# A change to a kernel

A Trainium2 kernel in raw Bass. Each change is traced through the code before it is run; then its result is given, and at the end why.

## The inputs

From the reference program:

~~~python
kernel_name = 'mk_lm_tower_d1_tok_ids256_r4_664faf'
~~~

The reference program's inputs, by name, type and shape:

~~~text
x: int32 [2, 2048]
L0_tok_emb_2: float32 [125000, 64]
L0_tok_emb_3: float32 [125000, 64]
L0_tok_emb_4: float32 [125000, 64]
L0_attn_Wk1: float32 [64, 64]
L0_attn_bk1: float32 [64]
L0_attn_Wk2: float32 [64, 64]
L0_attn_bk2: float32 [64]
L0_attn_Wq1: float32 [64, 64]
L0_attn_bq1: float32 [64]
L0_attn_Wq2: float32 [64, 64]
L0_attn_bq2: float32 [64]
L0_attn_Wv: float32 [64, 64]
L0_attn_bv: float32 [64]
L0_attn_ln_w: float32 [64]
L0_attn_ln_b: float32 [64]
L0_attn_Wo: float32 [64, 64]
L0_attn_bo: float32 [64]
L0_ffn_w1s: float32 [255, 64]
L0_ffn_b1s: float32 [255]
L0_ffn_w2s: float32 [255, 64, 64]
L0_ffn_b2s: float32 [255, 64]
~~~

## The kernel

This version passes the check below. Parts that the changes do not touch are left out, as marked.

~~~python
from contextlib import ExitStack
import concourse.bass as bass
from concourse import mybir
F32 = mybir.dt.float32
BF16 = mybir.dt.bfloat16
I32 = mybir.dt.int32
ALU = mybir.AluOpType
ACT = mybir.ActivationFunctionType
AXX = mybir.AxisListType.X
P = 128
B, T, D = 2, 2048, 64
K = 64
# ... lines 13 to 15 left out
NT = B * T // P
TB = T // P
GT = 4
NG = NT // GT
GN = GT * P
NODES = 255
LEVELS = 8
PAR = 64
NW = 9
GW = 32
MEAN, DEV, TOKEN = D + GW // 2, D + GW // 2 + 1, D + GW // 2 + 2
# ... lines 27 to 35 stand in the diff
NBLK = 170
COLUMNS = [("ID", P), ("MASK", P), ("IOTA", P), ("FREQ", 1), ("OFF", 1), ("ROUND", 1), ("EPS", NG // B * 3 * GT), ("W1", P), ("W2", P),
           ("WV", D), ("WO", D), ("TREE", NODES), ("B1", 1), ("B2K", 1), ("B2Q", 1), ("LNW", 1), ("LNB", 1), ("SEL", 5 * P), ("TOKEN", NT)]
C = {}
C_ALL = 0
for _name, _n in COLUMNS:
    C[_name] = C_ALL
    C_ALL += _n
class Chain:
    def __init__(self, eng, sem):
        self.eng, self.sem, self.n = eng, sem, 0
    def put(self, ins):
        self.n += 1
        ins.then_inc(self.sem, 1)
    def settle(self):
        self.eng.wait_ge(self.sem, self.n)
def build(nc, x, emb2, emb3, emb4, small, nodes, out):
    with ExitStack() as ctx:
        def sb(name, shape, dt=F32):
            return ctx.enter_context(nc.sbuf_tensor(name, shape, dt))
# ... lines 56 to 59 left out
        def sems(names):
            return [sem(n) for n in names.split()]
        tp = psum("tp", [P, 512])
        mm = psum("mm", [P, 2, 512])
        vr = psum("vr", [P, 2, GT, D])
# ... lines 65 to 67 left out
        cw = sb("cw", [P, C_ALL])
        def const(name, rows=P, n=None):
            return cw[0:rows, C[name]:C[name] + (n or dict(COLUMNS)[name])]
        ident, mask, iota = const("ID"), const("MASK"), const("IOTA")
        tri64 = sb("tri64", [P, P], BF16)
        ones64 = sb("ones64", [P, P], BF16)
        onesb = sb("onesb", [P, P], BF16)
        iotab = sb("iotab", [1, PAR], BF16)
        sel = sb("sel", [P, 5, P], BF16)
        lw = sb("lw", [D + 1, D + 1])
        wo_s = sb("wo_s", [D + 1, D])
        xi = sb("xi", [NT, 3 + P], I32)
        xf = sb("xf", [NT, 3 + P])
        hs = sb("hs", [NT, 3, P])
        hq = sb("hq", [NT, 3, P])
        idx = sb("idx", [P, 3, NT], I32)
        emb = sb("emb", [P, NT, 3, D])
# ... lines 85 to 88 left out
        ri = sb("ri", [P, 3 * GT], I32)
        xln = sb("xln", [P, 2, GT, D])
        h2 = sb("h2", [P, NT, D])
# ... lines 92 to 104 left out
        pay = sb("pay", [P, NT, PW])
        path, pscore = (scratch[:, n * 2 * GN:(n + 1) * 2 * GN].rearrange("p (t w) -> p t w", t=GT) for n in (3, 4))
        lg = sb("lg", [P, GT, NW])
        la = sb("la", [P, 2, GT, NW])
        gw = sb("gw", [P, 2, GT, NW])
        gr = sb("gr", [P, GT, NW])
        one = sb("one", [P, NT, PAR], BF16)
# ... lines 112 to 126 stand in the diff
        yTs = sb("yTs", [D, 4 * P])
# ... lines 128 to 147 stand in the diff
        d_hash, p_hash, d_idx, d_lw, p_lw, d_wo, d_ones = sems("d_hash p_hash d_idx d_lw p_lw d_wo d_ones")
# ... lines 149 to 162 stand in the diff
            return slice(t * P, (t + 1) * P)
        def tiles(g):
            return slice(g * GT, (g + 1) * GT)
        ids = x.rearrange("b t -> (b t)")
        gps = [tree[:].rearrange("p a b -> p (a b)"), mm[:].rearrange("p a b -> p (a b)")]
        gtp = sc[:].rearrange("p a b -> p (a b)").bitcast(BF16)[:, 0:P]
        yT = vr[0:D].rearrange("p a b c -> p (a b c)")
        yps = ws[:, 0]
        rows_out = out.rearrange("b t d -> (b t) d")
        block = ctx.enter_context(nc.Block())
        @block.sync
        def _(sp):
            rows = ids.rearrange("(n p) -> n p", p=P)
            sp.dma_start(xi[0:NT, 3:3 + P], rows).then_inc(s_ids, 16)
# ... lines 177 to 193 stand in the diff
            page = slots[0:OV0].rearrange("(q a) d -> q a d", q=P)
            for c in range(PAR // CH):
# ... lines 196 to 211 stand in the diff
                    for j, table in enumerate((emb2, emb3, emb4)):
                        pool.indirect_dma_start(emb[:, t, j, :], None, table,
                                                bass.IndirectOffsetOnAxis(idx[:, j, t:t + 1], 0)).then_inc(g_emb[g], 16)
            def scatter(g):
                pool.wait_ge(d_slot, g + 1)
                pool.wait_ge(d_pay, g + 1)
                for t in range(g * GT, (g + 1) * GT):
                    pool.indirect_dma_start(slots, bass.IndirectOffsetOnAxis(idx1[:, t:t + 1], 0), pay[:, t, :], None,
                                            bounds_check=SLOTS - 1, oob_is_err=False).then_inc(g_scat[g], 16)
            pool.wait_ge(d_idx, 1)
            AHEAD = NG
            for g in range(NG + AHEAD):
# ... lines 224 to 249 stand in the diff
            act.wait_ge(d_ones, 1)
            def encode(g):
                act.wait_ge(p_xT, g + 1)
                act.copy(xT[0:D, g % 2, :], tp[0:D, :]).then_inc(a_xT, 1)
                act.wait_ge(p_hid, g + 1)
                act.activation(hid[:], mm[:, 0, :], ACT.Gelu, bias=const("B1")).then_inc(a_hid, 1)
            def turn_nrm(g):
                act.wait_ge(p_nT, g + 1)
                act.copy(nT[0:D, :], tp[0:D, :]).then_inc(a_nT, 1)
            def phases(g):
                act.wait_ge(p_v, g + 1)
                act.copy(vs[:, g % 2], vr[:, 0]).then_inc(a_v, 1)
# ... lines 262 to 271 left out
            def turn_xf(g):
                act.wait_ge(p_fT, g + 1)
                act.copy(fT[0:D, :], tp[0:D, :]).then_inc(a_fT, 1)
            def features(g):
# ... lines 276 to 278 left out
                act.copy(kft[:], mm[:, 1, :].rearrange("p (t f) -> p t f", t=GT)).then_inc(a_kft, 1)
            def weights(g):
                act.wait_ge(d_walk, g + 1)
# ... lines 282 to 295 left out
            def turn_weights(q):
                act.wait_ge(p_gt, q + 1)
                act.copy(gT[:, q % 2, :], gtp).then_inc(a_gt, 1)
            def turn_pages(q):
                act.wait_ge(p_x, q + 1)
                if q >= 2:
                    act.wait_ge(d_z, 4 * q - 4)
                xT4 = tp[0:D, :].rearrange("p (a b) -> p a b", a=4)
                act.copy(x1[0:D, q % 2], xT4)
                act.copy(x1[D:P, q % 2], xT4)
                act.copy(xb[0:D, q % 2], xT4).then_inc(a_x, 1)
            def results(q):
                act.wait_ge(p_mm, q + 1)
                if q:
                    act.wait_ge(p_y, q)
                act.copy(yTs[:], yT).then_inc(a_y, 1)
            turn_weights(0)
            turn_pages(0)
            for q in range(PAR // 4 + 1):
                if q + 1 < PAR // 4:
                    turn_weights(q + 1)
# ... lines 317 to 328 stand in the diff
            pe.wait_ge(s_ident, 16)
            pe.wait_ge(d_hash, 1)
            for j in range(3):
                last = pe.transpose(tp[:, j * NT:(j + 1) * NT], hs[:, j, :], ident[0:NT, 0:NT])
            last.then_inc(p_hash, 1)
            pe.wait_ge(d_lw, 1)
            pe.matmul(ws[0:D + 1, 0, 0, :], lw[:], const("WO", D + 1), start=True, stop=True).then_inc(p_lw, 1)
            def increments(g):
# ... lines 337 to 342 left out
                for t in range(GT):
                    last = pe.matmul(ws[:, 1, t, :], kft[:, t, :], vs[:, g % 2, t, :], start=True, stop=True)
                last.then_inc(p_st, 1)
            def attend(g):
                pe.wait_ge(d_mask, g + 1)
                pe.wait_ge(a_v, min(g + 2, NG))
                for t in range(GT):
                    n = g * GT + t
                    first = n % TB == 0
                    last = pe.matmul(vr[:, 1, t, :], pt[:, t, :], vs[:, g % 2, t, :], start=True, stop=first)
                    if not first:
                        pe.wait_ge(d_state, n)
                        last = pe.matmul(vr[:, 1, t, :], feat[:, g % 2, 1, tile(t)], st[:, n % (2 * GT), :],
                                         start=False, stop=True)
                last.then_inc(p_retr, 1)
            def turn_x(g):
# ... lines 359 to 363 left out
                for t in range(GT):
                    last = pe.transpose(tp[0:D, tile(t)], xln[:, g % 2, t, :], ident)
                last.then_inc(p_xT, 1)
            def hidden(g):
                pe.wait_ge(a_xT, g + 1)
                if g >= 5:
                    pe.wait_ge(d_rank, g - 4)
                pe.matmul(mm[:, 0, :], const("W1", D), xT[0:D, g % 2, :], start=True, stop=True).then_inc(p_hid, 1)
            def turn_nrm(g):
                pe.wait_ge(d_nrm, g + 1)
                pe.wait_ge(a_xT, min(g + 3, NG))
                for t in range(GT):
                    last = pe.transpose(tp[0:D, tile(t)], nrm[:, t, :], ident)
                last.then_inc(p_nT, 1)
            def phases(g):
                for t in range(GT):
                    last = pe.matmul(vr[:, 0, t, :], xT[:, g % 2, tile(t)], wv, start=True, stop=True)
                last.then_inc(p_v, 1)
                pe.wait_ge(a_hid, g + 1)
                pe.matmul(mm[:, 1, :], const("W2", D), hid[0:D, :], start=True, stop=True).then_inc(p_phk, 1)
                pe.matmul(mm[:, 0, :], cw[D:P, C["W2"]:C["W2"] + P], hid[D:P, :], start=True, stop=True).then_inc(p_phq, 1)
            def project(g):
                pe.wait_ge(a_nT, g + 1)
                pe.wait_ge(d_state, min(GT * (g + 2), NT - 1))
                for t in range(GT):
                    last = pe.matmul(ws[:, 0, t, :], nT[:, tile(t)], wo_s[:], start=True, stop=True)
                last.then_inc(p_wo, 1)
            def turn_xf(g):
                pe.wait_ge(d_xf, g + 1)
                pe.wait_ge(a_nT, min(g + 2, NG))
                for t in range(GT):
                    last = pe.transpose(tp[0:D, tile(t)], pay[:, g * GT + t, 0:D], ident)
                last.then_inc(p_fT, 1)
            def ranks(g):
                pe.wait_ge(d_one, g + 1)
# ... lines 399 to 404 stand in the diff
                    if g:
                        parts.append((ones64[:], lsum[:]))
                    for n, (a, b) in enumerate(parts):
                        last = pe.matmul(mm[:, 0, t * PAR:(t + 1) * PAR], a, b, start=(n == 0), stop=(n == len(parts) - 1))
                last.then_inc(p_rank, 1)
            def scores(g):
                pe.wait_ge(a_sin, g + 1)
                for t in range(GT):
                    last = pe.transpose(mm[:, 1, tile(t)], feat[:, g % 2, 0, tile(t)], ident)
                last.then_inc(p_kft, 1)
                if g:
                    pe.wait_ge(d_mask, g)
                for t in range(GT):
                    last = pe.matmul(sc[:, t, :], feat[:, g % 2, 0, tile(t)], feat[:, g % 2, 1, tile(t)], start=True, stop=True)
                last.then_inc(p_sc, 1)
            def node_scores(g):
                pe.wait_ge(a_fT, g + 1)
                if g:
                    pe.wait_ge(d_read, g)
                for t in range(GT):
                    last = pe.matmul(tree[:, t, 0:NODES], fT[:, tile(t)], wtree, start=True, stop=True)
                last.then_inc(p_tree, 1)
            pe.wait_ge(s_small, 16)
            for k in range(NG + 4):
# ... lines 429 to 439 left out
                    attend(k - 1)
                if 0 <= k - 2 < NG:
                    project(k - 2)
                if 0 <= k - 3 < NG:
                    turn_xf(k - 3)
                if 0 <= k - 4 < NG:
# ... lines 446 to 458 stand in the diff
                    pe.wait_ge(a_gt, q)
                pe.wait_ge(d_parts, 4 * q // CH + 1)
                c = 4 * q % CH * GW
                pe.transpose(gtp, parts[:, 4 * q // CH % 2, c:c + 4 * GW], identb).then_inc(p_gt, 1)
            def turn_pages(q):
                if q:
                    pe.wait_ge(a_x, q)
                pe.wait_ge(s_xs, 16 * (4 * q // CH + 1))
                for n in range(4):
                    last = pe.transpose(tp[0:D, tile(n)], xs[:, 4 * q + n, 0:D], ident)
                last.then_inc(p_x, 1)
            def spread(n):
                pe.wait_ge(a_gt, n // 4 + 1)
                if n > 1:
                    pe.wait_ge(d_z, n - 1)
                u = slice(n % 4 * GW, (n % 4 + 1) * GW)
                for c in range(5):
                    last = pe.matmul(gps[n % 2][:, tile(c)], sel[u, c, :], gT[u, n // 4 % 2, :], start=True, stop=True)
                last.then_inc(p_g, 1)
            def node_products(q, part):
                z, last = zT[:, q % 2], None
                blocks = [(0, W01 + (q >> 3), 0, 4), (1, W23 + (q >> 1), 0, 4), (2, W45 + 2 * q, 0, 2), (2, W45 + 2 * q + 1, 2, 2)]
                blocks += [(c, blk + 4 * q + t, t, 1) for c, blk in ((3, W7), (4, W6)) for t in range(4)]
                for n in ((0, 4), (1, 5), (2, 3, 6), (7, 8, 9, 10, 11))[part]:
                    c, blk, page, count = blocks[n]
                    rows = P if c < 4 else D + NW
                    cols = slice(page * P, (page + count) * P)
                    last = pe.matmul(yT[:, cols], wf[0:rows, blk, :], z[0:rows, c, cols], start=(c == 0), stop=(n == 11))
                if part == 3:
                    last.then_inc(p_mm, 1)
            def turn_back(q):
                if q:
                    pe.wait_ge(d_y, q)
                for t in range(4):
                    last = pe.transpose(yps[:, t, :], yTs[:, tile(t)], ident[0:D, 0:D])
                last.then_inc(p_y, 1)
            pe.wait_ge(s_wf, 64)
            pe.wait_ge(d_pg, 1)
# ... lines 497 to 499 left out
            for n in range(PAR + 5):
# ... lines 501 to 504 left out
                if n + 1 < PAR:
                    spread(n + 1)
                if n % 4 == 0 and q >= 2:
                    pe.wait_ge(a_y, q - 1)
                    turn_back(q - 2)
                if 4 <= n < PAR + 4:
# ... lines 511 to 532 stand in the diff
            ch = Chain(dve, dv)
            put, settle = ch.put, ch.settle
            put(dve.memset(xi[0:1, 0:3], 0))
            settle()
            dve.wait_ge(s_ids, 32)
            put(dve.tensor_copy(xf[:], xi[:]))
            settle()
            h = hs
            put(dve.scalar_tensor_tensor(out=h[:, 0, :], in0=xf[:, 2:2 + P], scalar=float(PRIME), in1=xf[:, 3:3 + P],
                                         op0=ALU.mult, op1=ALU.add))
            settle()
            put(dve.scalar_tensor_tensor(out=h[:, 1, :], in0=xf[:, 1:1 + P], scalar=float(PRIME ** 2), in1=h[:, 0, :],
                                         op0=ALU.mult, op1=ALU.add))
            settle()
            put(dve.scalar_tensor_tensor(out=h[:, 2, :], in0=xf[:, 0:P], scalar=float(PRIME ** 3), in1=h[:, 1, :],
                                         op0=ALU.mult, op1=ALU.add))
            settle()
            put(dve.tensor_scalar(hq[:], h[:], 1.0 / VOCAB, ROUND, ALU.mult, ALU.add))
            settle()
            put(dve.tensor_scalar(hq[:], hq[:], ROUND, float(VOCAB), ALU.subtract, ALU.mult))
            settle()
            put(dve.tensor_tensor(h[:], h[:], hq[:], ALU.subtract))
            settle()
            put(dve.tensor_scalar(hq[:], h[:], 0.0, float(VOCAB), ALU.is_lt, ALU.mult))
            settle()
            dve.tensor_tensor(h[:], h[:], hq[:], ALU.add).then_inc(d_hash, 1)
            dve.wait_ge(p_hash, 1)
            dve.tensor_copy(idx[:], tp[:, 0:3 * NT].rearrange("p (j t) -> p j t", j=3)).then_inc(d_idx, 1)
# ... lines 561 to 563 left out
            put(dve.memset(onesb[:], 1.0))
            put(dve.memset(ones64[:], float(PAR)))
            put(dve.memset(onesf[:], 1.0))
            put(dve.memset(lsum[:], 0.0))
            dve.wait_ge(s_small, 16)
            dve.wait_ge(s_ident, 16)
            put(dve.tensor_scalar(lw[:], cw[0:D + 1, 0:D + 1], const("LNW", D + 1), None, ALU.mult))
            settle()
            dve.tensor_copy(lw[:, D:D + 1], const("LNB", D + 1)).then_inc(d_lw, 1)
            put(dve.tensor_tensor(rtmp[:].rearrange("p a b -> p (a b)")[:, 0:P], mask, ident, ALU.subtract))
            put(dve.tensor_copy(iotab[:], iota[0:1, 0:PAR]))
            put(dve.tensor_copy(sel[:].rearrange("p a b -> p (a b)"), const("SEL")))
            settle()
            put(dve.tensor_scalar(tri64[:], rtmp[:].rearrange("p a b -> p (a b)")[:, 0:P], float(PAR), None, ALU.mult))
            dve.wait_ge(p_lw, 1)
            dve.tensor_copy(wo_s[:], ws[0:D + 1, 0, 0, :]).then_inc(d_wo, 1)
            def embed(g):
                t0, par = g * GT, g % 2
                dve.wait_ge(g_emb[g], 16 * 3 * GT)
# ... lines 583 to 589 left out
            def residual(g):
                dve.wait_ge(p_wo, g + 1)
                dve.tensor_tensor(h2[:, tiles(g), :], h2[:, tiles(g), :], ws[:, 0], ALU.add).then_inc(d_res, 1)
            def causal(g):
                dve.wait_ge(p_sc, g + 1)
                dve.tensor_tensor(pt[:], sc[:], bc_mid(mask, [P, GT, P]), ALU.mult).then_inc(d_mask, 1)
            def state(g):
                dve.wait_ge(p_st, g + 1)
                for t in range(GT):
# ... lines 599 to 602 left out
                    if n % TB == 0:
                        ins = dve.tensor_copy(new, ws[:, 1, t, :])
                    else:
                        dve.wait_ge(d_state, n)
                        ins = dve.tensor_tensor(new, ws[:, 1, t, :], old, ALU.add)
                    ins.then_inc(d_state, 1)
            def split(g):
# ... lines 610 to 619 left out
                dve.tensor_tensor(p3, gr[:], p2, ALU.subtract).then_inc(d_pay, 1)
            def layernorms(a, r, f):
# ... lines 622 to 663 left out
                    put(dve.tensor_copy(pay[:, tiles(f), TOKEN], cw[:, C["TOKEN"] + f * GT:C["TOKEN"] + (f + 1) * GT]))
                for n, src, dst, done in sorted(jobs, key=lambda q: q[0]):
                    if n == 1 and r:
                        dve.wait_ge(p_nT, r)
                    for t in range(GT):
                        c = n * GT + t
                        ins = dve.tensor_scalar(dst[:, t, :], src[:, t, :], mv[:, c, 0:1], ry[:, c:c + 1], ALU.subtract, ALU.mult)
                        if t < GT - 1:
                            put(ins)
                        else:
                            ins.then_inc(done, 1)
            def keep(g):
                dve.wait_ge(d_xln, g + 1)
                put(dve.scalar_tensor_tensor(out=h2[:, tiles(g), :], in0=tsum[:, g % 2], scalar=0.25, in1=xln[:, g % 2],
                                             op0=ALU.mult, op1=ALU.add))
            def descend(level):
# ... lines 680 to 685 left out
                else:
                    here = path[:, :, w - 1:2 * w - 1]
                    put(dve.scalar_tensor_tensor(out=kids[:, :, :, 1], in0=sc_l, scalar=0.0, in1=here,
                                                 op0=ALU.is_gt, op1=ALU.mult))
                    settle()
                    put(dve.tensor_tensor(kids[:, :, :, 0], here, kids[:, :, :, 1], ALU.subtract))
                settle()
            def reduce_phase(g):
# ... lines 694 to 696 left out
                dve.scalar_tensor_tensor(out=pr[:], in0=pn[:], scalar=-ROUND, in1=pu[:], op0=ALU.add,
                                         op1=ALU.subtract).then_inc(d_phase, 1)
            def walk(g):
# ... lines 700 to 704 left out
                dve.tensor_copy(one[:, tiles(g), :], path[:, :, PAR - 1:2 * PAR - 1]).then_inc(d_one, 1)
                descend(6)
                dve.tensor_tensor(pscore[:, :, 1:NODES], tree[:, :, 1:NODES], path[:, :, 1:NODES], ALU.mult).then_inc(d_read, 1)
                dve.wait_ge(d_read, g + 1)
                for level in range(1, 7):
                    w = 1 << level
                    col = 8 if level == 6 else level
                    put(dve.tensor_reduce(lg[:, :, col], pscore[:, :, w - 1:2 * w - 1], AXX, ALU.add))
                put(dve.tensor_reduce(lg[:, :, 6:8], pscore[:, :, 127:255].rearrange("p t (j s) -> p t s j", s=2), AXX, ALU.add))
# ... lines 714 to 716 left out
                dve.scalar_tensor_tensor(out=la[:, g % 2], in0=lg[:], scalar=-1.0, in1=lg[:],
                                         op0=ALU.mult, op1=ALU.max).then_inc(d_walk, 1)
            def place(g):
                t0 = g * GT
                dve.wait_ge(p_rank, g + 1)
                dve.wait_ge(d_one, g + 1)
                dve.tensor_tensor(rtmp[:], mm[:, 0, 0:GT * PAR].rearrange("p (t w) -> p t w", t=GT), one[:, tiles(g), :],
# ... lines 724 to 738 stand in the diff
                    reduce_phase(k - 1)
                if 0 <= k - 3 < NG:
                    residual(k - 3)
                if 0 <= k - 5 < NG:
                    place(k - 5)
                if k - 3 < NG:
                    layernorms(k, k - 2, k - 3)
# ... lines 746 to 748 left out
                    causal(k - 1)
                    state(k - 1)
                if 0 <= k - 5 < NG:
                    split(k - 5)
                if 0 <= k - 4 < NG:
                    walk(k - 4)
                if k + 1 < NG:
# ... lines 756 to 798 stand in the diff
                dve.tensor_tensor(z[:, 4, :], w[:, 4, :], xc, ALU.mult).then_inc(d_z, 1)
            def tokens(dst, tmp, src):
                settle()
                put(dve.tensor_scalar(tmp, src, 0.0, float(FAR + 1), ALU.is_equal, ALU.mult))
                settle()
                put(dve.scalar_tensor_tensor(out=dst, in0=src, scalar=-1.0, in1=tmp, op0=ALU.add, op1=ALU.add))
            def finish(q):
                dve.wait_ge(p_y, q + 1)
                for t in range(4):
                    n = 4 * q + t
                    put(dve.scalar_tensor_tensor(out=ys[:, n, :], in0=xs[:, n, 0:D], scalar=xs[:, n, DEV:DEV + 1],
                                                 in1=yps[:, t, :], op0=ALU.mult, op1=ALU.add))
                settle()
                four = slice(4 * q, 4 * q + 4)
                dve.tensor_tensor(ys[:, four, :], ys[:, four, :], xs[:, four, MEAN:MEAN + 1].to_broadcast([P, 4, D]),
                                  ALU.add).then_inc(d_y, 1)
            def gather_parts(c):
                dve.wait_ge(s_xs, 16 * (c + 1))
                tokens(roi[:, c * CH:(c + 1) * CH], rot[:], xs[:, c * CH:(c + 1) * CH, TOKEN])
                if c >= 2:
                    dve.wait_ge(p_gt, CH // 4 * (c - 1))
                dve.tensor_copy(parts[:, c % 2].rearrange("p (a w) -> p a w", w=GW),
                                xs[:, c * CH:(c + 1) * CH, D:MEAN].bitcast(BF16)).then_inc(d_parts, 1)
            put(dve.memset(xb[D:P], 1.0))
            settle()
            gather_parts(0)
            for n in range(PAR + 2):
# ... lines 826 to 828 left out
                if n < PAR:
                    dve.wait_ge(p_g, n + 1)
                    dve.wait_ge(a_x, q + 1)
                    if n % 4 == 0 and q >= 2:
                        dve.wait_ge(p_mm, q - 1)
                    products(n, q % 2, n % 4, x1[:, q % 2, n % 4, :], xb[:, q % 2, n % 4, :])
# ... lines 835 to 861 stand in the diff
    r = np.arange(P)
    a[:, C["ID"]:C["ID"] + P] = r[:, None] == r[None]
    a[:, C["MASK"]:C["MASK"] + P] = r[:, None] <= r[None]
    a[:, C["IOTA"]:C["IOTA"] + P] = r[None]
    a[:, C["FREQ"]] = 2.0 ** (r % K // 16) / 2
    a[:, C["ROUND"]] = ROUND
    a[:, C["OFF"]] = np.where(r < K, 0.25, 0.0)
# ... lines 869 to 871 left out
    a[:, C["EPS"]:C["EPS"] + 3 * TB] = eps.reshape(P, 3 * TB)
    sel = a[:, C["SEL"]:C["SEL"] + 5 * P].reshape(P, 5, P)
    for row in range(P):
        if row % GW < 3 * NW:
            n = row % GW % NW
            if n < 8:
                sel[row, n // 2, n % 2 * D:(n % 2 + 1) * D] = 1.0
            else:
                sel[row, 4, 0:D] = 1.0
            sel[row, 4, D + n] = 1.0
    a[:, C["SEL"]:C["SEL"] + 5 * P] = sel.reshape(P, 5 * P)
    a[:, C["TOKEN"]:C["TOKEN"] + NT] = 1 + r[:, None] + P * np.arange(NT)
    a[:D, C["W1"]:C["W1"] + D], a[:D, C["W1"] + D:C["W1"] + P] = w["Wk1"], w["Wq1"]
    for n in range(2):
        a[:D, C["W2"] + n * K:C["W2"] + (n + 1) * K] = w["Wk2"]
        a[D:, C["W2"] + n * K:C["W2"] + (n + 1) * K] = w["Wq2"]
        a[n * K:(n + 1) * K, C["B2K"]] = w["bk2"]
        a[n * K:(n + 1) * K, C["B2Q"]] = w["bq2"]
    a[:D, C["B1"]], a[D:, C["B1"]] = w["bk1"], w["bq1"]
    a[:D, C["WV"]:C["WV"] + D], a[D, C["WV"]:C["WV"] + D] = w["Wv"], w["bv"]
    a[:D, C["WO"]:C["WO"] + D], a[D, C["WO"]:C["WO"] + D] = w["Wo"], w["bo"]
    a[:D, C["TREE"]:C["TREE"] + NODES], a[D, C["TREE"]:C["TREE"] + NODES] = w["w1s"].T, w["b1s"]
    a[:D, C["LNW"]], a[D, C["LNW"]] = w["ln_w"], 1.0
    a[:D, C["LNB"]], a[D, C["LNB"]] = w["ln_b"], 1.0
    return a
def lay_out_nodes(np, w2s, b2s):
    a = np.zeros((P, NBLK, D), np.float32)
    for c0, upper, count in ((W01, 0, 2), (W23, 2, 8), (W45, 4, 32)):
# ... lines 900 to 903 left out
    a[:D, W7:W7 + PAR] = w2s[127 + 2 * p].transpose(1, 0, 2)
    a[D:, W7:W7 + PAR] = w2s[128 + 2 * p].transpose(1, 0, 2)
    a[:D, W6:W6 + PAR] = w2s[63 + p].transpose(1, 0, 2)
    for level in range(6):
        a[D + level, W6:W6 + PAR] = b2s[(1 << level) - 1 + (p >> (6 - level))]
    a[D + 6, W6:W6 + PAR] = b2s[127 + 2 * p]
# ... lines 910 to 928 left out
~~~

## The check

Each version is built for the chip and then run in the instruction-level simulator with its race detector on. The run must end, and the outputs must be finite and agree with the reference within bounds. A version can fail by a data race, a semaphore race, a deadlock, NaN or inf, wrong values, a read of memory that it has not written, or a refusal by the build. The simulator fills memory that was never written with NaN and refuses most reads of bytes that still belong to an earlier tile.

## Change 1, to the kernel above

~~~diff
--- before.py
+++ after.py
@@ -27,9 +27,10 @@
 PW = D + GW // 2 + 4
 CH = 8
 OVP = 32
-SLOTS = (PAR + OVP) * P
+SLOTS = PAR * NT * P
 OV0 = PAR * P
 FAR = 1 << 16
+BEYOND = 1 << 20
 TWO_PI = 6.283185
 ROUND = 12582912.0
 W01, W23, W45, W7, W6 = 0, 2, 10, 42, 106
@@ -112,15 +113,17 @@
         lsum = sb("lsum", [P, PAR], BF16)
         lpart = sb("lpart", [P, PAR], BF16)
         rtmp = sb("rtmp", [P, GT, PAR])
-        row0 = sb("row0", [P, NT])
-        far = sb("far", [P, GT])
+        row0 = sb("row0", [P, GT])
         idx1 = sb("idx1", [P, NT], I32)
         wf = sb("wf", [P, NBLK, D])
         xs = emb[:].rearrange("p t j d -> p (t j d)")[:, 0:PAR * PW].rearrange("p (a w) -> p a w", w=PW)
         xov = sb("xov", [P, OVP, PW])
         parts = sb("parts", [P, 2, CH * GW], BF16)
-        xo1 = sb("xo1", [P, 2, D])
-        go1 = sb("go1", [P, GW], BF16)
+        xo4 = sb("xo4", [P, 4, PW])
+        xq = sb("xq", [P, 4, 2, D])
+        gq = sb("gq", [P, 4, GW], BF16)
+        mq = sb("mq", [P, 4, 4])
+        vq = sb("vq", [P, 4])
         x1, xb = (feat[:, n].rearrange("p a (t s) -> p a t s", t=4) for n in range(2))
         gT = sb("gT", [P, 2, P], BF16)
         zT = scratch[:].rearrange("p (b c s) -> p b c s", b=2, c=5)
@@ -128,20 +131,18 @@
         ys = sb("ys", [P, PAR, D])
         roi = sb("roi", [P, PAR], I32)
         rot = sb("rot", [P, CH])
-        mo1 = sb("mo1", [P, 4])
-        ro1 = sb("ro1", [P, 1])
-        io1 = sb("io1", [P, 1], I32)
-        yo1 = sb("yo1", [P, D])
-        ovr, ovinc, ovexc, onesf = (sb(n, [P, PAR]) for n in ("ovr", "ovinc", "ovexc", "onesf"))
-        ovi = sb("ovi", [P, PAR], I32)
-        occ = sb("occ", [PAR, 1])
+        io4 = sb("io4", [P, 4], I32)
+        yo4 = sb("yo4", [P, 4, D])
+        onesf = sb("onesf", [P, PAR])
+        cnt, oce, occ, exc, cu, cv = (sb(n, [PAR, 1]) for n in ("cnt", "oce", "occ", "exc", "cu", "cv"))
         oci = sb("oci", [PAR, 1], I32)
-        oce = sb("oce", [PAR, 1])
-        cmp = sb("cmp", [PAR, OVP])
-        pgi = sb("pgi", [1, OVP + 1], I32)
-        tk = sb("tk", [P, 5, NT])
-        tki = sb("tki", [P, 3, NT], I32)
-        idx2 = sb("idx2", [P, NT], I32)
+        ge1, page1 = (sb(n, [PAR, OVP]) for n in ("ge1", "page1"))
+        ub, vb = (sb(n, [PAR, P]) for n in ("ub", "vb"))
+        rowf = sb("rowf", [P, OVP])
+        valid = sb("valid", [P, OVP])
+        ovx = sb("ovx", [P, OVP], I32)
+        ovq = sb("ovq", [P, 4], I32)
+        pgi = sb("pgi", [1, OVP + 2], I32)
         slots = nc.dram_tensor("slots", (SLOTS, PW), F32, kind="Internal").ap()
         s_ids, s_ident, s_small, s_wf, s_slot0 = sems("s_ids s_ident s_small s_wf s_slot0")
         g_clear, dv = sems("g_clear dv")
@@ -149,14 +150,14 @@
         g_emb = [sem(f"g_emb{g}") for g in range(NG)]
         g_scat = [sem(f"g_scat{g}") for g in range(NG)]
         d_xln, d_phase, d_mask, d_state, d_res, d_nrm, d_xf = sems("d_xln d_phase d_mask d_state d_res d_nrm d_xf")
-        d_one, d_read, d_walk, d_rank, d_slot, d_pay = sems("d_one d_read d_walk d_rank d_slot d_pay")
+        d_one, d_read, d_walk, d_rank, d_slot, d_pay, d_count = sems("d_one d_read d_walk d_rank d_slot d_pay d_count")
         p_xT, p_hid, p_v, p_sc, p_phk, p_phq, p_retr, p_st = sems("p_xT p_hid p_v p_sc p_phk p_phq p_retr p_st")
         p_nT, p_wo, p_kft, p_fT, p_tree, p_rank = sems("p_nT p_wo p_kft p_fT p_tree p_rank")
         a_xT, a_hid, a_v, a_tk, a_tq, a_turn, a_w, a_nT, a_sin, a_kft, a_fT = sems("a_xT a_hid a_v a_tk a_tq a_turn a_w a_nT a_sin a_kft a_fT")
-        p_cnt, d_ovc, p_ovi, d_cmp, p_pg, d_pg, d_idx2 = sems("p_cnt d_ovc p_ovi d_cmp p_pg d_pg d_idx2")
-        g_second, s_xs, s_xov, d_parts = sems("g_second s_xs s_xov d_parts")
+        p_cnt, d_ovc, p_ovi, d_cmp, p_pg, d_pg, d_ovx = sems("p_cnt d_ovc p_ovi d_cmp p_pg d_pg d_ovx")
+        g_ovq, g_load, g_xov, s_xs, d_parts = sems("g_ovq g_load g_xov s_xs d_parts")
         p_gt, a_gt, p_x, a_x, p_g, d_z, p_mm, a_y, p_y, d_y = sems("p_gt a_gt p_x a_x p_g d_z p_mm a_y p_y d_y")
-        d_loop, p_ov, a_ov, d_yov, g_out, g_ov, g_turn, s_ov = sems("d_loop p_ov a_ov d_yov g_out g_ov g_turn s_ov")
+        d_loop, p_ov, a_ov, d_yov, g_out, g_ov, g_turn, g_step = sems("d_loop p_ov a_ov d_yov g_out g_ov g_turn g_step")
         def bc_mid(ap, shape):
             return ap.unsqueeze(1).to_broadcast(shape)
         def tile(t):
@@ -177,17 +178,17 @@
             sp.dma_start(xi[1:NT, 0:3], rows[0:NT - 1, P - 3:P]).then_inc(s_ids, 16)
             sp.dma_start(cw[:, 0:P], small[:, 0:P]).then_inc(s_ident, 16)
             sp.dma_start(cw[:, P:C_ALL], small[:, P:C_ALL]).then_inc(s_small, 16)
-            flat = slots.rearrange("(q a) d -> q (a d)", q=P)
+            flat = slots[0:OV0].rearrange("(q a) d -> q (a d)", q=P)
             quarter = (NBLK + 3) // 4
-            width, zero = SLOTS // P * PW, xov[:].rearrange("p a d -> p (a d)")
+            width, zero = OV0 // P * PW, xov[:].rearrange("p a d -> p (a d)")
             sp.wait_ge(g_clear, 1)
-            for n in range(3):
-                w = width // 3
+            for n in range(2):
+                w = width // 2
                 sp.wait_ge(g_emb[n], 16 * 3 * GT)
                 sp.dma_start(flat[:, n * w:(n + 1) * w], zero[:, 0:w]).then_inc(s_slot0, 16)
             for n in range(4):
                 b0, b1 = n * quarter, min(NBLK, (n + 1) * quarter)
-                sp.wait_ge(g_emb[n + 3], 16 * 3 * GT)
+                sp.wait_ge(g_emb[n + 2], 16 * 3 * GT)
                 sp.dma_start(wf[:, b0:b1, :].rearrange("p b d -> p (b d)"), nodes[:, b0 * D:b1 * D]).then_inc(s_wf, 16)
             for g in range(NG):
                 sp.wait_ge(g_scat[g], 16 * GT)
@@ -196,16 +197,10 @@
                 if c:
                     sp.wait_ge(s_xs, 16 * c)
                 sp.dma_start(xs[:, c * CH:(c + 1) * CH, :], page[:, c * CH:(c + 1) * CH, :]).then_inc(s_xs, 16)
-            sp.wait_ge(g_second, 16 * NT)
-            sp.dma_start(xov[:], slots[OV0:SLOTS].rearrange("(q a) d -> q a d", q=P)).then_inc(s_xov, 16)
-            sp.sem_inc(s_ov, 1)
-            npg = sp.value_load(pgi[0:1, OVP:OVP + 1], min_val=1, max_val=OVP)
-            with sp.Fori(0, npg) as j:
-                sp.wait_ge(g_ov, j * 16 + 16)
-                sp.sem_inc(s_ov, 1)
         @block.gpsimd
         def _(pool):
             pool.memset(xov[:], 0.0).then_inc(g_clear, 1)
+            pool.memset(xo4[:], 0.0)
             pool.memset(pay[:, :, D:PW], 0.0).then_inc(g_clear, 1)
             def gather(g):
                 for t in range(g * GT, (g + 1) * GT):
@@ -224,26 +219,39 @@
                 if g < NG:
                     gather(g)
                 if g == AHEAD - 1:
-                    pool.wait_ge(s_slot0, 48)
+                    pool.wait_ge(s_slot0, 32)
                 if g >= AHEAD - 1 and g - AHEAD + 1 < NG:
                     scatter(g - AHEAD + 1)
-            pool.wait_ge(d_idx2, 1)
-            for t in range(NT):
-                pool.indirect_dma_start(slots, bass.IndirectOffsetOnAxis(idx2[:, t:t + 1], 0), pay[:, t, :], None,
-                                        bounds_check=SLOTS - 1, oob_is_err=False).then_inc(g_second, 16)
+            pool.wait_ge(d_pg, 1)
+            nq = pool.value_load(pgi[0:1, OVP + 1:OVP + 2], min_val=1, max_val=OVP // 4)
+            pool.wait_ge(d_ovx, 1)
+            for g in range(NG):
+                pool.wait_ge(g_scat[g], 16 * GT)
+            pool.sem_inc(g_turn, 1)
+            with pool.Fori(0, nq) as j:
+                pool.tensor_copy(ovq[:], ovx[:, bass.ds(j * 4, 4)]).then_inc(g_ovq, 1)
+                pool.wait_ge(g_ovq, j + 1)
+                pool.sem_inc(g_step, 1)
+                for n in range(4):
+                    pool.indirect_dma_start(xo4[:, n, :], None, slots, bass.IndirectOffsetOnAxis(ovq[:, n:n + 1], 0),
+                                            bounds_check=SLOTS - 1, oob_is_err=False).then_inc(g_load, 16)
+                pool.wait_ge(g_load, j * 64 + 64)
+                pool.tensor_copy(xov[:, bass.ds(j * 4, 4), :], xo4[:]).then_inc(g_xov, 1)
+                pool.wait_ge(g_xov, j + 1)
             for n in range(PAR):
                 if n % 4 == 0:
                     pool.wait_ge(d_y, n // 4 + 1)
                 pool.indirect_dma_start(rows_out, bass.IndirectOffsetOnAxis(roi[:, n:n + 1], 0), ys[:, n, :], None,
                                         bounds_check=B * T - 1, oob_is_err=False).then_inc(g_out, 16)
-            npg = pool.value_load(pgi[0:1, OVP:OVP + 1], min_val=1, max_val=OVP)
-            with pool.Fori(0, npg) as j:
+            with pool.Fori(0, nq) as j:
                 pool.wait_ge(d_yov, j + 1)
+                pool.sem_inc(g_step, 1)
+                for n in range(4):
+                    pool.indirect_dma_start(rows_out, bass.IndirectOffsetOnAxis(io4[:, n:n + 1], 0), yo4[:, n, :], None,
+                                            bounds_check=B * T - 1, oob_is_err=False).then_inc(g_ov, 16)
+                pool.wait_ge(g_ov, j * 64 + 64)
                 pool.sem_inc(g_turn, 1)
-                pool.indirect_dma_start(rows_out, bass.IndirectOffsetOnAxis(io1[:], 0), yo1[:], None,
-                                        bounds_check=B * T - 1, oob_is_err=False).then_inc(g_ov, 16)
             pool.wait_ge(g_out, 16 * PAR)
-            pool.wait_ge(g_ov, npg * 16)
         @block.scalar
         def _(act):
             act.wait_ge(s_small, 16)
@@ -317,12 +325,12 @@
                     turn_pages(q + 1)
                 if q:
                     results(q - 1)
-            npg = act.value_load(pgi[0:1, OVP:OVP + 1], min_val=1, max_val=OVP)
-            with act.Fori(0, npg) as j:
+            nq = act.value_load(pgi[0:1, OVP + 1:OVP + 2], min_val=1, max_val=OVP // 4)
+            with act.Fori(0, nq) as j:
                 act.wait_ge(p_ov, j + 1)
-                act.copy(gT[0:GW, 0, :], gtp[0:GW, :])
-                act.copy(x1[:, 0, 0, :], tp[:, 0:P])
-                act.copy(xb[0:D, 0, 0, :], tp[0:D, 0:P]).then_inc(a_ov, 1)
+                act.copy(gT[:, 0, :], gtp)
+                act.copy(x1[:, 0], tp[:].rearrange("p (a b) -> p a b", a=4))
+                act.copy(xb[0:D, 0], tp[0:D, :].rearrange("p (a b) -> p a b", a=4)).then_inc(a_ov, 1)
         @block.tensor
         def _(pe):
             wv, wtree = const("WV", D + 1), const("TREE", D + 1)
@@ -399,6 +407,7 @@
                 pe.wait_ge(a_tq, min(g + 5, NG))
                 if g:
                     pe.wait_ge(d_rank, g)
+                    pe.wait_ge(d_count, g)
                 for t in range(GT):
                     parts = [(tri64[:], one[:, g * GT + t, :]), (onesb[0:1, :], iotab[:])]
                     parts += [(ones64[:], one[:, g * GT + u, :]) for u in range(t)]
@@ -446,13 +455,15 @@
                     ranks(k - 4)
                 if 0 <= k - 3 < NG:
                     node_scores(k - 3)
-            pe.wait_ge(d_slot, NG)
-            pe.matmul(vr[:, 0, 0, :], onesb[:], lsum[:], start=True, stop=True)
+            pe.wait_ge(d_count, NG)
             pe.matmul(vr[0:PAR, 0, 1, 0:1], lsum[:], onesb[:, 0:1], start=True, stop=True).then_inc(p_cnt, 1)
             pe.wait_ge(d_ovc, 1)
             pe.matmul(vr[0:PAR, 0, 1, 1:2], cw[0:PAR, C["MASK"]:C["MASK"] + PAR], oce[:], start=True, stop=True).then_inc(p_ovi, 1)
+            pe.matmul(vr[0:1, 0, 3, OVP:OVP + 1], onesf[0:PAR, 0:1], oce[:], start=True, stop=True)
             pe.wait_ge(d_cmp, 1)
-            pe.matmul(vr[0:1, 0, 2, 0:OVP], onesf[0:PAR, 0:1], cmp[:], start=True, stop=True).then_inc(p_pg, 1)
+            pe.matmul(vr[0:1, 0, 3, 0:OVP], cw[0:PAR, C["TOKEN"]:C["TOKEN"] + 1], page1[:], start=True, stop=True)
+            pe.matmul(vr[:, 0, 2, 0:OVP], ub[:], page1[:], start=True, stop=True)
+            pe.matmul(vr[:, 0, 2, OVP:2 * OVP], vb[:], page1[:], start=True, stop=True).then_inc(p_pg, 1)
             identb = onesb[:]
             def turn_weights(q):
                 if q:
@@ -511,22 +522,31 @@
                     if n % 4 == 0:
                         pe.wait_ge(d_z, n)
                     node_products(q - 1, n % 4)
-            npg = pe.value_load(pgi[0:1, OVP:OVP + 1], min_val=1, max_val=OVP)
-            with pe.Fori(0, npg) as j:
-                par = pe.value_load(pgi[0:1, bass.ds(j, 1)], min_val=0, max_val=PAR - 1)
-                pe.wait_ge(d_loop, j * 6 + 3)
-                pe.transpose(gtp[0:GW, :], go1[:], identb)
-                pe.transpose(tp[:, 0:P], xo1[:].rearrange("p a d -> p (a d)"), ident).then_inc(p_ov, 1)
+            nq = pe.value_load(pgi[0:1, OVP + 1:OVP + 2], min_val=1, max_val=OVP // 4)
+            with pe.Fori(0, nq) as j:
+                pe.wait_ge(d_loop, j * 8 + 4)
+                pe.transpose(gtp, gq[:].rearrange("p a w -> p (a w)"), identb)
+                for n in range(4):
+                    last = pe.transpose(tp[:, tile(n)], xq[:, n].rearrange("p a d -> p (a d)"), ident)
+                last.then_inc(p_ov, 1)
                 pe.wait_ge(a_ov, j + 1)
-                for c in range(5):
-                    last = pe.matmul(gps[0][:, tile(c)], sel[0:GW, c, :], gT[0:GW, 0, :], start=True, stop=True)
-                last.then_inc(p_g, 1)
-                pe.wait_ge(d_z, j + (PAR + 1))
-                for c, blk in enumerate([(par >> 5) + W01, (par >> 3) + W23, (par >> 1) + W45, par + W7, par + W6]):
-                    rows = P if c < 4 else D + NW
-                    last = pe.matmul(vr[:, 0, 0, :], zT[0:rows, 0, c, 0:P],
-                                     wf[0:rows, bass.ds(blk, 1), :].rearrange("p a d -> p (a d)"),
-                                     start=(c == 0), stop=(c == 4))
+                def spread4(n):
+                    pe.wait_ge(d_z, j * 4 + (PAR + n - 1))
+                    u = slice(n * GW, (n + 1) * GW)
+                    for c in range(5):
+                        last = pe.matmul(gps[n % 2][:, tile(c)], sel[u, c, :], gT[u, 0, :], start=True, stop=True)
+                    last.then_inc(p_g, 1)
+                spread4(0)
+                for n in range(4):
+                    if n < 3:
+                        spread4(n + 1)
+                    par = pe.value_load(pgi[0:1, bass.ds(j * 4 + n, 1)], min_val=0, max_val=PAR - 1)
+                    pe.wait_ge(d_z, j * 4 + (PAR + n + 1))
+                    for c, blk in enumerate([(par >> 5) + W01, (par >> 3) + W23, (par >> 1) + W45, par + W7, par + W6]):
+                        rows = P if c < 4 else D + NW
+                        last = pe.matmul(vr[:, 0, n, :], zT[0:rows, 0, c, tile(n)],
+                                         wf[0:rows, bass.ds(blk, 1), :].rearrange("p a d -> p (a d)"),
+                                         start=(c == 0), stop=(c == 4))
                 last.then_inc(p_mm, 1)
         @block.vector
         def _(dve):
@@ -724,15 +744,14 @@
                                   ALU.mult).then_inc(d_rank, 1)
                 put(dve.tensor_tensor(lpart[:], one[:, t0, :], one[:, t0 + 1, :], ALU.add))
                 dve.wait_ge(d_rank, g + 1)
-                put(dve.tensor_reduce(row0[:, tiles(g)], rtmp[:], AXX, ALU.add))
-                settle()
-                put(dve.tensor_scalar(far[:], row0[:, tiles(g)], float(OV0), float(FAR), ALU.is_ge, ALU.mult))
+                put(dve.tensor_reduce(row0[:], rtmp[:], AXX, ALU.add))
+                settle()
                 put(dve.tensor_tensor(lpart[:], lpart[:], one[:, t0 + 2, :], ALU.add))
+                dve.tensor_copy(idx1[:, tiles(g)], row0[:]).then_inc(d_slot, 1)
                 settle()
                 put(dve.tensor_tensor(lpart[:], lpart[:], one[:, t0 + 3, :], ALU.add))
                 settle()
-                put(dve.tensor_tensor(lsum[:], lsum[:], lpart[:], ALU.add))
-                dve.tensor_tensor(idx1[:, tiles(g)], row0[:, tiles(g)], far[:], ALU.add).then_inc(d_slot, 1)
+                dve.tensor_tensor(lsum[:], lsum[:], lpart[:], ALU.add).then_inc(d_count, 1)
             embed(0)
             for k in range(NG + 5):
                 if 0 <= k - 1 < NG:
@@ -756,43 +775,42 @@
                     embed(k + 1)
             dve.wait_ge(p_cnt, 1)
             put(dve.tensor_copy(onesb[:], ident))
-            put(dve.tensor_scalar(ovi[:], vr[:, 0, 0, :], float(P - 1), None, ALU.add))
+            put(dve.tensor_copy(cnt[:], vr[0:PAR, 0, 1, 0:1]))
             put(dve.tensor_scalar(oci[:], vr[0:PAR, 0, 1, 0:1], float(P - 1), None, ALU.add))
             settle()
-            put(dve.tensor_single_scalar(ovi[:], ovi[:], 7, op=ALU.logical_shift_right))
             put(dve.tensor_single_scalar(oci[:], oci[:], 7, op=ALU.logical_shift_right))
             settle()
             dve.tensor_scalar(oce[:], oci[:], -1.0, 0.0, ALU.add, ALU.max).then_inc(d_ovc, 1)
-            put(dve.tensor_scalar(ovr[:], ovi[:], -1.0, 0.0, ALU.add, ALU.max))
-            settle()
-            put(dve.tensor_tensor_scan(ovinc[:], onesf[:], ovr[:], 0.0, ALU.mult, ALU.add))
-            settle()
-            put(dve.tensor_tensor(ovexc[:], ovinc[:], ovr[:], ALU.subtract))
             dve.wait_ge(p_ovi, 1)
             put(dve.tensor_copy(occ[:], vr[0:PAR, 0, 1, 1:2]))
-            settle()
-            dve.tensor_scalar(cmp[:], iota[0:PAR, 0:OVP], occ[:], None, ALU.is_ge).then_inc(d_cmp, 1)
-            put(dve.tensor_scalar(pgi[0:1, OVP:OVP + 1], ovinc[0:1, PAR - 1:PAR], 1.0, None, ALU.max))
+            dve.wait_ge(d_ovc, 1)
+            put(dve.tensor_tensor(exc[:], vr[0:PAR, 0, 1, 1:2], oce[:], ALU.subtract))
+            settle()
+            put(dve.tensor_scalar(ge1[:], iota[0:PAR, 0:OVP], exc[:], None, ALU.is_ge))
+            put(dve.scalar_tensor_tensor(out=cu[:], in0=exc[:], scalar=-float(OV0), in1=cw[0:PAR, C["TOKEN"]:C["TOKEN"] + 1],
+                                         op0=ALU.mult, op1=ALU.add))
+            put(dve.scalar_tensor_tensor(out=cv[:], in0=exc[:], scalar=float(P), in1=cnt[:], op0=ALU.mult, op1=ALU.add))
+            settle()
+            put(dve.scalar_tensor_tensor(out=page1[:], in0=iota[0:PAR, 0:OVP], scalar=occ[:], in1=ge1[:],
+                                         op0=ALU.is_lt, op1=ALU.mult))
+            put(dve.tensor_scalar(ub[:], iota[0:PAR, :], 0.0, cu[:], ALU.mult, ALU.add))
+            put(dve.tensor_scalar(vb[:], iota[0:PAR, :], 0.0, cv[:], ALU.mult, ALU.add))
+            settle()
+            dve.memset(ovx[:], BEYOND).then_inc(d_cmp, 1)
             dve.wait_ge(p_pg, 1)
-            dve.tensor_scalar(pgi[0:1, 0:OVP], vr[0:1, 0, 2, 0:OVP], float(PAR - 1), None, ALU.min).then_inc(d_pg, 1)
-            tmp = ys[:].rearrange("p a d -> p (a d)")[:, 0:NT * PAR].rearrange("p (t w) -> p t w", t=NT)
-            put(dve.tensor_tensor(tmp, one[:], bc_mid(ovexc[:], [P, NT, PAR]), ALU.mult))
-            put(dve.tensor_copy(tki[:, 0, :], row0[:]))
-            put(dve.tensor_scalar(tk[:, 3, :], row0[:], float(OV0), None, ALU.is_ge))
-            settle()
-            put(dve.tensor_reduce(tk[:, 0, :], tmp, AXX, ALU.add))
-            put(dve.tensor_single_scalar(tki[:, 1, :], tki[:, 0, :], 13, op=ALU.logical_shift_right))
-            put(dve.tensor_scalar(tki[:, 2, :], tki[:, 0, :], 6, P - 1, ALU.logical_shift_right, ALU.bitwise_and))
-            settle()
-            put(dve.scalar_tensor_tensor(out=tk[:, 1, :], in0=tki[:, 2, :], scalar=float(OVP), in1=tk[:, 0, :],
+            dve.wait_ge(d_cmp, 1)
+            n1, m1 = OVP - 1, cw[:, C["TOKEN"] + 1:C["TOKEN"] + OVP]
+            put(dve.tensor_tensor(valid[:, 0:n1], vr[:, 0, 2, OVP:OVP + n1], m1, ALU.is_ge))
+            put(dve.memset(valid[:, n1:OVP], 0.0))
+            put(dve.scalar_tensor_tensor(out=rowf[:, 0:n1], in0=m1, scalar=float(PAR), in1=vr[:, 0, 2, 0:n1], op0=ALU.mult, op1=ALU.add))
+            put(dve.tensor_scalar(pgi[0:1, 0:OVP], vr[0:1, 0, 3, 0:OVP], -1.0, 0.0, ALU.add, ALU.max))
+            put(dve.tensor_scalar(pgi[0:1, OVP:OVP + 1], vr[0:1, 0, 3, OVP:OVP + 1], 3.0, 4.0, ALU.add, ALU.max))
+            settle()
+            put(dve.scalar_tensor_tensor(out=rowf[:, 0:n1], in0=valid[:, 0:n1], scalar=-float(BEYOND), in1=rowf[:, 0:n1],
                                          op0=ALU.mult, op1=ALU.add))
-            put(dve.tensor_scalar(tk[:, 4, :], tk[:, 3, :], -float(FAR), float(FAR), ALU.mult, ALU.add))
-            settle()
-            put(dve.scalar_tensor_tensor(out=tk[:, 2, :], in0=tki[:, 1, :], scalar=float(OV0 - 1), in1=tk[:, 1, :],
-                                         op0=ALU.add, op1=ALU.add))
-            settle()
-            dve.tensor_tensor(idx2[:], tk[:, 2, :], tk[:, 4, :], ALU.add).then_inc(d_idx2, 1)
-            settle()
+            dve.tensor_single_scalar(pgi[0:1, OVP + 1:OVP + 2], pgi[0:1, OVP:OVP + 1], 2, op=ALU.logical_shift_right).then_inc(d_pg, 1)
+            settle()
+            dve.tensor_scalar(ovx[:, 0:n1], rowf[:, 0:n1], float(BEYOND - PAR - 1), None, ALU.add).then_inc(d_ovx, 1)
             def products(n, b, page, xa, xc):
                 z, w = zT[:, b, :, tile(page)], gps[n % 2][:, 0:5 * P].rearrange("p (c s) -> p c s", c=5)
                 dve.tensor_tensor(z[:, 0:4, :], w[:, 0:4, :], bc_mid(xa, [P, 4, P]), ALU.mult)
@@ -835,27 +853,33 @@
                 if n % 4 == 1 and q >= 2:
                     finish(q - 2)
             finish(PAR // 4 - 1)
-            dve.wait_ge(s_xov, 16)
-            npg = dve.value_load(pgi[0:1, OVP:OVP + 1], min_val=1, max_val=OVP)
-            with dve.Fori(0, npg) as j:
-                page = xov[:, bass.ds(j, 1), :]
+            nq = dve.value_load(pgi[0:1, OVP + 1:OVP + 2], min_val=1, max_val=OVP // 4)
+            with dve.Fori(0, nq) as j:
+                dve.wait_ge(g_xov, j + 1)
+                page = xov[:, bass.ds(j * 4, 4), :]
                 step = lambda ins: ins.then_inc(d_loop, 1)
-                step(dve.tensor_scalar(xo1[:], page[:, :, 0:D].to_broadcast([P, 2, D]), 1.0, None, ALU.mult))
-                step(dve.tensor_scalar(go1[:].unsqueeze(1), page[:, :, D:MEAN].bitcast(BF16), 1.0, None, ALU.mult))
-                step(dve.tensor_scalar(mo1[:].unsqueeze(1), page[:, :, MEAN:PW], 1.0, None, ALU.mult))
-                dve.wait_ge(d_loop, j * 6 + 3)
-                tok = mo1[:, TOKEN - MEAN:TOKEN - MEAN + 1]
-                step(dve.tensor_scalar(ro1[:], tok, 0.0, float(FAR + 1), ALU.is_equal, ALU.mult))
-                dve.wait_ge(d_loop, j * 6 + 4)
-                dve.wait_ge(s_ov, j + 1)
-                step(dve.scalar_tensor_tensor(out=io1[:], in0=tok, scalar=-1.0, in1=ro1[:], op0=ALU.add, op1=ALU.add))
-                dve.wait_ge(p_g, j + (PAR + 1))
-                products(0, 0, 0, x1[:, 0, 0, :], xb[:, 0, 0, :])
+                for h in range(2):
+                    step(dve.tensor_copy(xq[:, :, h, :], page[:, :, 0:D]))
+                step(dve.tensor_copy(gq[:], page[:, :, D:MEAN].bitcast(BF16)))
+                step(dve.tensor_copy(mq[:], page[:, :, MEAN:PW]))
+                step(dve.tensor_copy(vq[:], valid[:, bass.ds(j * 4, 4)]))
+                dve.wait_ge(g_turn, j + 1)
+                dve.wait_ge(d_loop, j * 8 + 5)
+                step(dve.scalar_tensor_tensor(out=vq[:], in0=mq[:, :, TOKEN - MEAN], scalar=-float(FAR + 1), in1=vq[:],
+                                              op0=ALU.add, op1=ALU.mult))
+                dve.wait_ge(d_loop, j * 8 + 6)
+                step(dve.tensor_scalar(io4[:], vq[:], float(FAR), None, ALU.add))
+                dve.wait_ge(a_ov, j + 1)
+                for n in range(4):
+                    dve.wait_ge(p_g, j * 4 + (PAR + n + 1))
+                    products(n, 0, n, x1[:, 0, n, :], xb[:, 0, n, :])
                 dve.wait_ge(p_mm, j + (PAR // 4 + 1))
-                step(dve.scalar_tensor_tensor(out=yo1[:], in0=xo1[:, 0, :], scalar=mo1[:, DEV - MEAN:DEV - MEAN + 1],
-                                              in1=vr[:, 0, 0, :], op0=ALU.mult, op1=ALU.add))
-                dve.wait_ge(d_loop, j * 6 + 6)
-                dve.tensor_scalar(yo1[:], yo1[:], mo1[:, 0:1], None, ALU.add).then_inc(d_yov, 1)
+                for n in range(4):
+                    ins = dve.scalar_tensor_tensor(out=yo4[:, n, :], in0=xq[:, n, 0, :], scalar=mq[:, n, DEV - MEAN:DEV - MEAN + 1],
+                                                   in1=vr[:, 0, n, :], op0=ALU.mult, op1=ALU.add)
+                step(ins)
+                dve.wait_ge(d_loop, j * 8 + 8)
+                dve.tensor_tensor(yo4[:], yo4[:], mq[:, :, 0:1].to_broadcast([P, 4, D]), ALU.add).then_inc(d_yov, 1)
                 dve.wait_ge(d_yov, j + 1)
 def lay_out_small(np, w):
     a = np.zeros((P, C_ALL), np.float32)
~~~

### Trace

1. The hunks, in order.
- Constants: SLOTS becomes 64·32·128 = 262144 and BEYOND = 1<<20 appears.
- Buffers: `row0` shrinks. `xo4`, `xq`, `gq`, `mq`, `vq`, `io4`, `yo4`, `ub`, `vb`, `page1`, `rowf`, `valid`, `ovx`, `ovq` are new. The second-scatter buffers go.
- Semaphores: d_count, d_ovx, g_ovq, g_load, g_xov, g_step come in; g_second, s_xov, s_ov, d_idx2 go.
- sync: only the first OV0 rows are zeroed, by two DMAs; the overflow load and its loop go.
- gpsimd: `xo4` memset, s_slot0 wait 32, a gather loop over four-page groups, and a four-page output loop.
- scalar: four-page copies.
- tensor: a d_count wait in ranks, new matmuls into `vr`, and a four-page loop.
- vector: `place`, the overflow arithmetic, and a four-page loop.

2. Zeroing. PW = 64+16+4 = 84. Width is 8192/128·84 = 5376 and w = 2688. `zero` is 32·84 = 2688 wide, an exact fit. The pool waits `s_slot0, 32`, two DMAs of 16, before it scatters or later overwrites `xov`. Rows above 8192 stay unwritten, so the gather indices have to avoid any that no token filled.

3. Index arithmetic. A token's row is 64·rank + parent, at most 262143, within SLOTS. For overflow page j of parent p0, `cu` = p0+1−8192·exc. `m1` is 1+p+128(j+1), and m1·64 + cu − 65 = 8192(j+1−exc)+64p+p0, which is the row of rank 128(j+1−exc)+p. `valid` tests 128·exc+cnt ≥ m1, that is rank < cnt. Invalid entries keep +BEYOND, at or above 2^20, beyond SLOTS−1, and are skipped. All sums stay below 2^24. Skipped lanes of `xo4` keep zeros or old finite data, and `vq` = 0 gives io4 = FAR, skipped at the output. No unwritten DRAM row is read.

4. Page numbers. pgi[j] = (p0+1)−1, clamped at 0. The count is max(total+3, 4)>>2: total 0 gives 1, total 31 gives 8, matching `max_val=OVP // 4`. Column 31 of `valid` is memset to 0 and column 31 of `ovx` stays BEYOND.

5. `place`. `ranks(g)` reads `lsum` after `pe.wait_ge(d_count, g)`, and DVE updates it in place(g) after p_rank g+1. `idx1` is written after the settle behind `row0`, and d_slot then releases the scatter. The order holds in both directions.

6. Pool gather loop. Trip 0: ovq copied, g_ovq 1; four DMAs bring g_load to 64; the xov copy brings g_xov to 1, waited. Trip 1 rewrites `ovq` after g_load ≥ 64 and `xo4` after g_xov ≥ 1. Last trip j=7 waits 512 and 8. The `xo4` memset has no increment, but the later g_ovq copy on the same queue is waited before the DMAs. The g_scat waits order the DRAM writes before these reads.

7. DVE overflow loop. Steps per trip: xq 2, gq 3, mq 4, vq 5, vq 6, io4 7, yo4 8. PE waits j·8+4, so xq and gq are complete. The last wait j·8+8 matches. `io4` and `yo4` are rewritten only after `g_turn, j + 1`; the pool adds 1 before the loops and 1 after each `g_ov, j * 64 + 64`. Rewriting `xq` at j+1 follows p_mm of j, which follows the transposes.

8. PE overflow loop. spread4(0) waits d_z 63 at j=0, covering page 62, the last user of gps[0]. spread4(1) waits 64, covering page 63 on gps[1]. At j=1 spread4(0) waits 67, covering page 2 of j=0. DVE waits p_g 65 to 68, then 69 to 72. p_mm 17 follows the four products. These counts agree.

9. `vr` during the overflow arithmetic. It is [P, 2, 4, 64] fp32: 2048 bytes per partition, exactly one bank. PE writes vr[0:PAR,0,1,0:1] with p_cnt, then waits d_ovc. DVE's reads for `cnt` and `oci` precede the settle before `oce`, so the next PE write is ordered after them.

10. Next comes `pe.matmul(vr[0:PAR, 0, 1, 1:2], ...).then_inc(p_ovi, 1)`, and directly behind it the added `pe.matmul(vr[0:1, 0, 3, OVP:OVP + 1], onesf[0:PAR, 0:1], oce[:], ...)`. The `pe.wait_ge(d_cmp, 1)` stands only after this second matmul. DVE, released by `dve.wait_ge(p_ovi, 1)`, runs `tensor_copy(occ[:], vr[0:PAR, 0, 1, 1:2])` and then the `exc` subtraction, both reading `vr`. Is the added matmul ordered before or after those reads? p_ovi rises when the first matmul completes, which says nothing of the second. d_cmp comes after the reads, but PE reaches that wait too late. d_ovc precedes both sides. Neither order is enforced.

11. Do the two meet under the bank rule? The columns differ: 65 against 224 of the bank. The Trainium skill's PSUM page says a TensorE write and a VectorE read on one bank × 32-partition quadrant at once raise PSUM_COLLISION whichever addresses they touch. The write is on partition 0, quadrant 0; the read covers partitions 0 to 63. The same quadrant of the same bank is used. The old sequence had a wait between each increment and the next matmul into `vr`, so it had no such pair.

12. Remaining places. The three matmuls after d_cmp follow DVE's settled reads. DVE reads them after p_pg. d_pg rises after a settle behind those reads, and PE waits d_pg before the page phase. `valid` takes one PSUM input and one SBUF input, which is legal. `onesf` keeps its ones while `onesb` becomes the identity. g_step is never waited on in the printed lines, harmless. New SBUF is roughly 3 KiB net per partition; the total cannot be formed from the printed lines.

13. Weighing. Index arithmetic, loop counts and reuse close. The one fault is the unordered pair on the `vr` bank: the total-count matmul behind p_ovi against DVE's reads of `occ` and `exc`. It needs no particular data, as this code runs once per kernel, and the numbers would otherwise come out right. The forecast is a report of a data race as a PSUM bank conflict. The doubt left is whether the detector counts disjoint columns of a bank.

Verdict before the run: it fails with a data race (chance of passing: 23 in 100).

### Result

The version failed with a data race.

~~~text
PsumBankConflict: PSUM bank conflict (core 0): DVE READ(vr) and the earlier PE WRITE(vr) both use PSUM bank 3, partitions 0-31, and nothing orders them: the earlier instruction is PE instruction #521 and engine DVE is only synchronized with PE instructions through #520.
Prior Instruction I-1919 :  PE Matmult out=[dt.float32@vr_set+224:[[512, 1], [1, 1]]] in=[dt.float32@oce_set:[[1, 64], [1, 1]], dt.float32@onesf_set:[[64, 64], [1, 1]]] start_tensor_calc=True stop_tensor_calc=True tile_size=(64, 32) tile_position=(0, 0) 
Current Instruction I-4516 : DVE TensorCopy wait:S[p_ovi]>=1 out=[dt.float32@occ_set:[[1, 64], [1, 1]]] in=[dt.float32@vr_set+65:[[512, 64], [1, 1]]]  update:S[dv]++1
~~~

## Trying a fix

Step 10 found this fault. PE #521, Matmult I-1919, writes `vr`+224 behind `p_ovi`, which covers PE only through #520; I-4516 reads `vr`+65 for `occ` in bank 3, partitions 0-31. The increment belongs on I-1919, the last matmul before `pe.wait_ge(d_cmp, 1)`.

~~~diff
--- before.py
+++ after.py
@@ -459,6 +459,6 @@
             pe.matmul(vr[0:PAR, 0, 1, 0:1], lsum[:], onesb[:, 0:1], start=True, stop=True).then_inc(p_cnt, 1)
             pe.wait_ge(d_ovc, 1)
-            pe.matmul(vr[0:PAR, 0, 1, 1:2], cw[0:PAR, C["MASK"]:C["MASK"] + PAR], oce[:], start=True, stop=True).then_inc(p_ovi, 1)
-            pe.matmul(vr[0:1, 0, 3, OVP:OVP + 1], onesf[0:PAR, 0:1], oce[:], start=True, stop=True)
+            pe.matmul(vr[0:PAR, 0, 1, 1:2], cw[0:PAR, C["MASK"]:C["MASK"] + PAR], oce[:], start=True, stop=True)
+            pe.matmul(vr[0:1, 0, 3, OVP:OVP + 1], onesf[0:PAR, 0:1], oce[:], start=True, stop=True).then_inc(p_ovi, 1)
             pe.wait_ge(d_cmp, 1)
             pe.matmul(vr[0:1, 0, 3, 0:OVP], cw[0:PAR, C["TOKEN"]:C["TOKEN"] + 1], page1[:], start=True, stop=True)
~~~

Matmuls complete in program order, so `p_ovi` now covers both writes before DVE reads `occ` and `exc`. The next PE writes wait for `d_cmp`, behind a settle after those reads. `p_ovi` still rises once, no space is added, and neither matmul needs anything from DVE beyond `d_ovc`. The remaining risk is a second fault in the overflow arithmetic or the four-page loops, which the first run did not reach; their printed counts close. Chance of passing: 79 in 100.

The patched version passed the check.

The run confirms that moving the `p_ovi` increment one matmul later removes the conflict; the patched version was not run on a chip. The patch cures the fault and keeps the whole change. It gives up only the chance for DVE to read `occ` before the total-count matmul ends. The forecast's "which the first run did not reach" is too wide: the failing `occ` read is itself in the overflow arithmetic.

## Why change 1 failed

The rule is to keep two engines apart by PSUM bank and 32-partition quadrant, not by address. It is in the Trainium skill's PSUM page, which reports that colliding readers mostly get wrong data, so on a chip the read could return wrong data if the two overlap in time. Before the change, `pe.wait_ge(d_cmp, 1)` directly followed the `p_ovi` matmul and protected the `occ` read. Not run on a chip.

The trace in hindsight. The forecast of the trace was right, and steps 10 and 11 decided it. The failing run settles the doubt in step 13, whether the checker counts disjoint columns: it does. That run reports only the conflict, so it does not confirm step 3's claim about unwritten rows or the loop counts of steps 6 to 8. The patched version leaves all of those lines as the change wrote them and passes, which supports both for the inputs of the check. Step 12's space remark left its total open because lines were left out; the patch adds no buffer, so the pass shows that the total fits.

To carry over. When a matmul is added behind one that already carries a semaphore increment, check whether the engine released by that increment reads or writes the same PSUM bank and 32-partition quadrant, even in other columns, with nothing ordering the two. If it does, the increment can move to the added matmul, a wait for the end of the other engine's accesses can stand before that matmul, or its output can go to another bank or quadrant.
